# A change to a kernel

A Trainium2 kernel in Tile for eight cores. Each change is traced through the code before it is run; then its result is given, and at the end why.

## The inputs

From the reference program:

~~~python
kernel_name = 'mk_adaln_d1_jaxref_r4_b2df3d'
~~~

The reference program's inputs, by name, type and shape, before any split over the cores:

~~~text
L0_attn_x: bfloat16 [2, 2048, 256]
L0_attn_Wq: bfloat16 [256, 256]
L0_attn_bq: bfloat16 [256]
L0_attn_Aq: bfloat16 [8, 256]
L0_attn_Bq: bfloat16 [256, 8]
L0_attn_Wk: bfloat16 [256, 256]
L0_attn_bk: bfloat16 [256]
L0_attn_Ak: bfloat16 [8, 256]
L0_attn_Bk: bfloat16 [256, 8]
L0_attn_Wv: bfloat16 [256, 256]
L0_attn_bv: bfloat16 [256]
L0_attn_Av: bfloat16 [8, 256]
L0_attn_Bv: bfloat16 [256, 8]
L0_attn_Wo: bfloat16 [256, 256]
L0_attn_bo: bfloat16 [256]
L0_attn_Ao: bfloat16 [8, 256]
L0_attn_Bo: bfloat16 [256, 8]
L0_ffn_gate_w: bfloat16 [8, 256]
L0_ffn_shared_gate: bfloat16 [512, 256]
L0_ffn_shared_up: bfloat16 [512, 256]
L0_ffn_shared_down: bfloat16 [256, 512]
L0_ffn_r_gate: bfloat16 [8, 512, 256]
L0_ffn_r_up: bfloat16 [8, 512, 256]
L0_ffn_r_down: bfloat16 [8, 256, 512]
L0_c: bfloat16 [2, 256]
L0_wmod: bfloat16 [256, 1536]
~~~

## The kernel

This version passes the check below.

~~~python
import numpy as np
import concourse.bass as bass
import concourse.tile as tile
from concourse import mybir
dt = mybir.dt
AF = mybir.ActivationFunctionType
OP = mybir.AluOpType
F32, F16, BF, I32 = dt.float32, dt.float16, dt.bfloat16, dt.int32
KAPPA = 3.6
EPS = 1e-5
SQRT_MAGIC = 532487669.0
NQ = 128
NB = 3
def input_shard_spec():
    return {"L0_attn_x": ("core_a", None, None), "L0_c": ("core_a", None)}
def _constants():
    c = np.zeros((128, 4 * 128 + 2), np.float32)
    c[:, 0:128] = np.eye(128)
    for r in range(4):
        a = 32 * r
        c[a : a + 16, 128 + a + 16] = 1.0
        c[a : a + 16, 256 + a : 256 + a + 16] = KAPPA * KAPPA
        c[a + 16, 384 + a : 384 + a + 32] = 1.0
        c[a + 16, 512] = 1.0
        c[a + 16, 513] = -1.0
    return c.astype(mybir.dt.np(BF))
def kernel(tc: tile.TileContext, ins: dict, outs: list) -> None:
    nc = tc.nc
    P = "L0_attn_"
    x_d = ins[P + "x"]
    out_d = outs[0]
    PS = bass.MemoryType.PSUM
    with (
        nc.allow_low_precision(reason="16-bit operands of matmuls"),
        tc.tile_pool(name="sb", bufs=1) as sb,
        tc.tile_pool(name="pp", bufs=4) as pp,
        tc.tile_pool(name="psS", bufs=2, space=PS) as psS,
        tc.tile_pool(name="psA", bufs=1, space=PS) as psA,
        tc.tile_pool(name="psM", bufs=1, space=PS) as psM,
    ):
        pro_cm = tc.tile_pool(name="pro", bufs=1)
        pro = pro_cm.__enter__()
        pid = nc.sync.partition_id()
        X = [pro.tile([128, 4, 256], BF, name=f"X{j}") for j in range(4)]
        for j in range(4):
            src = x_d[0, bass.ds(((pid + j) % 4) * 512, 512), :]
            nc.sync.dma_start(X[j][:], src.rearrange("(t p) d -> p t d", p=128))
        cc_ = pro.tile([128, 2], BF, name="cc_")
        nc.scalar.dma_start(cc_[:], ins["L0_c"][0, :].rearrange("(t p) -> p t", p=128))
        W = {n: pro.tile([128, 2, 256], BF, name="W" + n) for n in "kqvo"}
        def load_w(eng, n):
            eng.dma_start(W[n][:], ins[P + "W" + n][:, :].rearrange("(t p) c -> p t c", p=128))
        wmod = pro.tile([128, 2, 1536], BF, name="wmod")
        wm_src = ins["L0_wmod"][:, :].rearrange("(t p) c -> p t c", p=128)
        load_w(nc.scalar, "k")
        load_w(nc.scalar, "q")
        nc.scalar.dma_start(wmod[:, :, 0:512], wm_src[:, :, 0:512])
        nc.scalar.preload_act_table_set("exp_and_others")
        load_w(nc.sync, "v")
        nc.sync.dma_start(wmod[:, :, 512:1536], wm_src[:, :, 512:1536])
        load_w(nc.sync, "o")
        tab = sb.tile([128, 514], BF, name="tab")
        nc.gpsimd.dma_start(tab[:], nc.inline_tensor(_constants(), name="cst_tab")[:])
        idb, s1, kmask = tab[:, 0:128], tab[:, 128:256], tab[:, 256:384]
        A, B = {}, {}
        for n in "kqvo":
            A[n] = pro.tile([8, 256], BF, name="A" + n)
            B[n] = pro.tile([128, 2, 8], BF, name="B" + n)
        def load_ab(n):
            nc.gpsimd.dma_start(B[n][:], ins[P + "B" + n][:, :].rearrange("(t p) c -> p t c", p=128))
            nc.gpsimd.dma_start(A[n][:], ins[P + "A" + n][:, :])
        def row(n):
            t = pro.tile([1, 16, 32], BF, name="row" + n)
            nc.vector.memset(t[:], 0.0)
            nc.gpsimd.dma_start(t[:, :, 0:16], ins[P + n][:].rearrange("(o h d) -> o h d", o=1, d=16))
            return t[:].rearrange("o h d -> o (h d)")
        load_ab("k")
        load_ab("q")
        bq_row = row("bq")
        load_ab("v")
        load_ab("o")
        bv_row = row("bv")
        bo_bc = pro.tile([128, 256], BF, name="bo_bc")
        nc.gpsimd.dma_start(bo_bc[:], ins[P + "bo"][:].partition_broadcast(128))
        gwn = pro.tile([8, 256], BF, name="gwn")
        nc.gpsimd.dma_start(gwn[:], ins["L0_ffn_gate_w"][:, :])
        wgT = sb.tile([128, 2, 4608], BF, name="wgT")
        wuT = sb.tile([128, 2, 4608], BF, name="wuT")
        wdT = sb.tile([128, 4, 2304], BF, name="wdT")
        for dst, rn, sn in ((wgT, "r_gate", "shared_gate"), (wuT, "r_up", "shared_up")):
            nc.sync.dma_start_transpose(dst[:, :, 4096:4608], ins["L0_ffn_" + sn][:, :])
            nc.sync.dma_start_transpose(dst[:, :, 0:4096], ins["L0_ffn_" + rn][:, :, :].rearrange("e f h -> (e f) h"))
        nc.sync.dma_start_transpose(wdT[:, :, 2048:2304], ins["L0_ffn_shared_down"][:, :])
        nc.sync.dma_start_transpose(wdT[:, :, 0:2048], ins["L0_ffn_r_down"][:, :, :].rearrange("e h f -> (e h) f"))
        wkT = pro.tile([128, 2, 16, 32], F16, name="wkT")
        wqT = pro.tile([128, 2, 16, 32], F16, name="wqT")
        wks = pro.tile([128, 2, 16, 32], F16, name="wks")
        for t in (wkT, wqT, wks):
            nc.vector.memset(t[:], 0.0)
        ones = sb.tile([128, 128], BF, name="ones")
        nc.vector.memset(ones[:], 1.0)
        V = [sb.tile([128, 4, 16, 32], BF, name=f"V{j}") for j in range(4)]
        for j in range(4):
            nc.gpsimd.memset(V[j][:, :, :, 16:32], 0.0)
            nc.gpsimd.memset(V[j][:, :, :, 16:17], 1.0)
        mhalf = sb.tile([128, 4], F32, name="mhalf")
        nc.gpsimd.memset(mhalf[:], -0.5)
        id16 = sb.tile([128, 128], F16, name="id16")
        nc.vector.tensor_copy(id16[:], idb)
        sgn = sb.tile([128, 2], F32, name="sgn")
        nc.vector.tensor_copy(sgn[:], tab[:, 512:514])
        kone, qneg = sgn[:, 0:1], sgn[:, 1:2]
        selF = sb.tile([128, 128], F32, name="selF")
        th = pro.tile([128, 2], F32, name="th")
        nc.scalar.activation(th[:], cc_[:], AF.Tanh, scale=0.5)
        sc2 = pro.tile([128, 2], F16, name="sc2")
        nc.vector.scalar_tensor_tensor(out=sc2[:], in0=th[:], scalar=1.0, in1=cc_[:], op0=OP.add, op1=OP.mult)
        T2 = psS.tile([128, NB, 512], F32, name="T2", tag="S")
        def mod_cols(mp, ms):
            for k, m in enumerate(ms):
                for h in range(2):
                    for t in range(2):
                        nc.tensor.matmul(
                            mp[:, 2 * k + h : 2 * k + h + 1],
                            wmod[:, t, 256 * m + 128 * h : 256 * m + 128 * h + 128],
                            sc2[:, t : t + 1],
                            start=(t == 0),
                            stop=(t == 1),
                            skip_group_check=True,
                        )
        mod_cols(T2[:, 1, :], (0, 1))
        sa = sb.tile([128, 2], F32, name="sa")
        ca1 = sb.tile([128, 2], F32, name="ca1")
        ca2 = sb.tile([128, 2], F32, name="ca2")
        nc.vector.tensor_scalar(out=sa[:], in0=T2[:, 1, 0:2], scalar1=0.5, scalar2=None, op0=OP.mult)
        nc.vector.tensor_scalar(out=ca1[:], in0=T2[:, 1, 2:4], scalar1=0.5, scalar2=1.0, op0=OP.mult, op1=OP.add)
        nc.vector.tensor_mul(ca2[:], ca1[:], ca1[:])
        def lora_bt(n, bp):
            for t in range(2):
                nc.tensor.matmul(bp[:, 128 * t : 128 * t + 128], B[n][:, t, :], idb, start=True, stop=True, skip_group_check=True)
            bt = pro.tile([8, 256], BF, name="bt" + n)
            nc.vector.tensor_scalar(out=bt[:], in0=bp, scalar1=2.0, scalar2=None, op0=OP.mult)
            return bt
        def wT(n, bt, o):
            for cc in range(2):
                for ot in range(2):
                    oo = o[:, cc, 128 * ot : 128 * ot + 128]
                    nc.tensor.matmul(oo, W[n][:, ot, 128 * cc : 128 * cc + 128], idb, start=True, stop=False, skip_group_check=True)
                    nc.tensor.matmul(oo, A[n][:, 128 * cc : 128 * cc + 128], bt[:, 128 * ot : 128 * ot + 128], start=False, stop=True, skip_group_check=True)
        T1 = psS.tile([128, NB, 512], F32, name="T1", tag="S")
        btk = lora_bt("k", T1[0:8, 0, 0:256])
        btq = lora_bt("q", T1[0:8, 0, 256:512])
        wpk = T1[:, 1, :].rearrange("p (c o) -> p c o", c=2)
        wpq = T1[:, 2, :].rearrange("p (c o) -> p c o", c=2)
        wT("k", btk, wpk)
        wT("q", btq, wpq)
        nc.vector.tensor_copy(wkT[:, :, :, 0:16], wpk.rearrange("p c (h d) -> p c h d", d=16))
        for cc in range(2):
            nc.scalar.activation(
                wks[:, cc, :, 0:16], wpk[:, cc, :].rearrange("p (h d) -> p h d", d=16), AF.Copy, scale=ca2[:, cc : cc + 1]
            )
        nc.vector.tensor_copy(wqT[:, :, :, 0:16], wpq.rearrange("p c (h d) -> p c h d", d=16))
        gm = pro.tile([128, 4, 128], F16, name="gm")
        gp = T2[:, 0, :].rearrange("p (g m) -> p g m", g=4)
        for g in range(4):
            for cc in range(2):
                nc.tensor.matmul(
                    gp[:, g, :],
                    wkT[:, cc, 4 * g : 4 * g + 4, :].rearrange("p h d -> p (h d)"),
                    wks[:, cc, 4 * g : 4 * g + 4, :].rearrange("p h d -> p (h d)"),
                    start=(cc == 0),
                    stop=(cc == 1),
                    skip_group_check=True,
                )
        nc.vector.tensor_mul(gm[:], gp, kmask.rearrange("p (o m) -> p o m", o=1).to_broadcast([128, 4, 128]))
        st = pro.tile([128, 16, 6], F32, name="st")
        mv = pro.tile([128, 16, 2], F32, name="mv")
        rs = pro.tile([128, 16], F32, name="rs")
        nm = pro.tile([128, 16], F32, name="nm")
        z = pro.tile([128, 16, 256], F16, name="z")
        hT = [pro.tile([128, 2, 512], F16, name=f"hT{j}") for j in range(4)]
        def stats(t):
            nc.vector.bn_stats(st[:, t, :], X[t // 4][:, t % 4, :])
            nc.vector.bn_aggr(mv[:, t, :], st[:, t, :])
        def rstd(t0, t1):
            nc.gpsimd.tensor_scalar(out=rs[:, t0:t1], in0=mv[:, t0:t1, 1], scalar1=EPS, scalar2=None, op0=OP.add)
            nc.gpsimd.tensor_tensor(out=rs[:, t0:t1], in0=rs[:, t0:t1], in1=mhalf[:, 0 : t1 - t0], op=OP.pow)
            nc.gpsimd.tensor_scalar(out=nm[:, t0:t1], in0=mv[:, t0:t1, 0], scalar1=-1.0, scalar2=None, op0=OP.mult)
            nc.gpsimd.tensor_mul(nm[:, t0:t1], nm[:, t0:t1], rs[:, t0:t1])
        def norm(t, eng):
            xt = X[t // 4][:, t % 4, :]
            if eng == "act":
                nc.scalar.activation(z[:, t, :], xt, AF.Identity, scale=rs[:, t : t + 1], bias=nm[:, t : t + 1])
            else:
                nc.gpsimd.tensor_scalar(
                    out=z[:, t, :], in0=xt, scalar1=rs[:, t : t + 1], scalar2=nm[:, t : t + 1], op0=OP.mult, op1=OP.add
                )
        def flip(t, tp):
            for cc in range(2):
                nc.tensor.transpose(tp[:, cc, 128 * (t % 4) : 128 * (t % 4) + 128], z[:, t, 128 * cc : 128 * cc + 128], id16[:])
        def modulate(j, tp, a, b, act):
            for cc in range(2):
                if act:
                    nc.scalar.activation(hT[j][:, cc, a:b], tp[:, cc, a:b], AF.Identity, scale=ca1[:, cc : cc + 1], bias=sa[:, cc : cc + 1])
                else:
                    nc.vector.tensor_scalar(
                        out=hT[j][:, cc, a:b], in0=tp[:, cc, a:b], scalar1=ca1[:, cc : cc + 1], scalar2=sa[:, cc : cc + 1], op0=OP.mult, op1=OP.add
                    )
        kT = [[sb.tile([128, 512], F16, name=f"kT{g}_{j}") for j in range(4)] for g in range(4)]
        qT = [sb.tile([128, 4, NQ], F16, name=f"qT{c}") for c in range(4)]
        def hw(w, cc, g):
            return w[:, cc, 4 * g : 4 * g + 4, :].rearrange("p h d -> p (h d)")
        def proj_q(c):
            qp = psM.tile([128, 4, NQ], F32, name="qp", tag="m")
            for g in range(4):
                for cc in range(2):
                    nc.tensor.matmul(qp[:, g, :], hw(wqT, cc, g), hT[0][:, cc, NQ * c : NQ * c + NQ], start=(cc == 0), stop=False, skip_group_check=True)
                nc.tensor.matmul(qp[:, g, :], bq_row[:, 128 * g : 128 * g + 128], ones[0:1, 0:NQ], start=False, stop=True, skip_group_check=True)
            qq = pro.tile([128, 4, NQ], F16, name="qq", bufs=2)
            nc.vector.tensor_scalar(out=qq[:], in0=qp[:], scalar1=0.25, scalar2=None, op0=OP.mult)
            yield
            gq = psM.tile([128, 4, NQ], F32, name="gq", tag="m")
            for g in range(4):
                nc.tensor.matmul(gq[:, g, :], gm[:, g, :], qq[:, g, :], start=True, stop=True, skip_group_check=True)
            tq = pro.tile([128, 4, NQ], BF, name="tq", bufs=2)
            nc.vector.tensor_mul(tq[:], gq[:], qq[:])
            yield
            uq = psM.tile([128, 4, NQ], F32, name="uq", tag="m")
            nc.tensor.matmul(uq[:], s1, tq[:], start=True, stop=True)
            mm = pro.tile([128, 4, NQ], F32, name="mm", bufs=2)
            nc.vector.tensor_scalar(
                out=mm[:].bitcast(I32), in0=uq[:].bitcast(I32), scalar1=0.5, scalar2=SQRT_MAGIC, op0=OP.mult, op1=OP.add
            )
            nc.vector.scalar_tensor_tensor(out=qT[c][:], in0=mm[:], scalar=qneg, in1=qq[:], op0=OP.mult, op1=OP.add)
            yield
        def k_mm(o, g, j):
            for cc in range(2):
                nc.tensor.matmul(o, hw(wkT, cc, g), hT[j][:, cc, :], start=(cc == 0), stop=(cc == 1), skip_group_check=True)
        def k_out(o, g, j, act):
            if act:
                nc.scalar.activation(kT[g][j][:], o, AF.Identity, bias=kone)
            else:
                nc.vector.tensor_scalar(out=kT[g][j][:], in0=o, scalar1=kone, scalar2=None, op0=OP.add)
        def v_mm(o, t):
            for cc in range(2):
                nc.tensor.matmul(o, hT[t // 4][:, cc, 128 * (t % 4) : 128 * (t % 4) + 128], wvT[:, cc, :], start=(cc == 0), stop=(cc == 1), skip_group_check=True)
        def v_out(o, t, act):
            dst = V[t // 4][:, t % 4 : t % 4 + 2, :, 0:16]
            src = o.rearrange("p (t h d) -> p t h d", t=2, d=16)
            if act:
                nc.scalar.copy(dst, src)
            else:
                nc.vector.tensor_copy(dst, src)
        tp0 = psA.tile([128, 2, 512], F16, name="tp0", tag="av", padded_shape=[128, 2, 512])
        stats(0)
        rstd(0, 1)
        norm(0, "act")
        flip(0, tp0)
        modulate(0, tp0, 0, 128, False)
        for t in range(1, 4):
            stats(t)
        rstd(1, 4)
        for t in range(1, 4):
            norm(t, "act" if t != 2 else "pool")
            flip(t, tp0)
        modulate(0, tp0, 128, 512, True)
        T3 = psS.tile([128, NB, 512], F32, name="T3", tag="S")
        for g in range(3):
            k_mm(T3[:, g, :], g, 0)
        k_out(T3[:, 0, :], 0, 0, True)
        k_out(T3[:, 1, :], 1, 0, True)
        k_out(T3[:, 2, :], 2, 0, True)
        for _ in proj_q(0):
            pass
        T4 = psS.tile([128, NB, 512], F32, name="T4", tag="S")
        k_mm(T4[:, 0, :], 3, 0)
        k_out(T4[:, 0, :], 3, 0, False)
        wvT = pro.tile([128, 2, 256], F16, name="wvT")
        btv = lora_bt("v", T4[0:8, 1, 0:256])
        wpv = T4[:, 2, :].rearrange("p (c o) -> p c o", c=2)
        wT("v", btv, wpv)
        nc.vector.tensor_copy(wvT[:], wpv)
        nc.gpsimd.tensor_copy(selF[:], tab[:, 384:512])
        def v_pair(t):
            vp = psM.tile([128, 512], F32, name="vp", tag="m")
            v_mm(vp[:, 0:256], t)
            v_mm(vp[:, 256:512], t + 1)
            v_out(vp[:], t, False)
        v_pair(0)
        v_pair(2)
        done = {0}
        def block(j):
            for t in range(4 * j, 4 * j + 4):
                stats(t)
            rstd(4 * j, 4 * j + 4)
            for t in range(4 * j, 4 * j + 4):
                norm(t, "pool")
            yield
            tp = psM.tile([128, 2, 512], F16, name="tp", tag="m", padded_shape=[128, 2, 512])
            for t in range(4 * j, 4 * j + 4):
                flip(t, tp)
            modulate(j, tp, 0, 512, False)
            yield
            for g in range(4):
                kp = psM.tile([128, 512], F32, name="kp", tag="m")
                k_mm(kp[:], g, j)
                k_out(kp[:], g, j, False)
                yield
            for t in (4 * j, 4 * j + 2):
                v_pair(t)
                yield
            done.add(j)
        ga_bc = sb.tile([128, 256], F32, name="ga_bc")
        gb_bc = sb.tile([128, 256], F32, name="gb_bc")
        woT = sb.tile([128, 4, 256], F16, name="woT")
        xr = sb.tile([128, 4, 256], F32, name="xr")
        gwT = sb.tile([128, 2, 8], BF, name="gwT")
        sbm = sb.tile([128, 2], F32, name="sbm")
        cb1 = sb.tile([128, 2], F32, name="cb1")
        iota = sb.tile([128, 8], F32, name="iota")
        for e in range(8):
            nc.gpsimd.memset(iota[:, e : e + 1], float(e))
        def gate_bc(dst, m, half):
            g_ = psM.tile([128, 256], F32, name="g_", tag="m")
            for t in range(2):
                nc.tensor.matmul(
                    g_[:], sc2[:, t : t + 1].to_broadcast([128, 128]), wmod[:, t, 256 * m : 256 * m + 256], start=(t == 0), stop=(t == 1)
                )
            gv = pro.tile([128, 256], F32, name="gv", bufs=2)
            nc.vector.tensor_scalar(out=gv[:], in0=g_[:], scalar1=0.5, scalar2=None, op0=OP.mult)
            sg = pro.tile([128, 256], F32, name="sg", bufs=2)
            one = 0.5 if half else 1.0
            nc.gpsimd.tensor_scalar(out=sg[:], in0=gv[:], scalar1=0.0, scalar2=2.0 * one, op0=OP.is_ge, op1=OP.mult)
            ng = pro.tile([128, 256], F32, name="ng", bufs=2)
            nc.vector.tensor_scalar(out=ng[:], in0=gv[:], scalar1=-1.0, scalar2=0.25, op0=OP.mult, op1=OP.max)
            nc.vector.tensor_tensor(out=ng[:], in0=gv[:], in1=ng[:], op=OP.max)
            nc.vector.scalar_tensor_tensor(out=dst[:], in0=sg[:], scalar=-one, in1=ng[:], op0=OP.add, op1=OP.mult)
        def late():
            mp2 = psM.tile([128, 512], F32, name="mp2", tag="m")
            mod_cols(mp2[:, 0:4], (3, 4))
            nc.vector.tensor_scalar(out=sbm[:], in0=mp2[:, 0:2], scalar1=0.5, scalar2=None, op0=OP.mult)
            nc.vector.tensor_scalar(out=cb1[:], in0=mp2[:, 2:4], scalar1=0.5, scalar2=1.0, op0=OP.mult, op1=OP.add)
            yield
            gate_bc(ga_bc, 2, False)
            yield
            gate_bc(gb_bc, 5, True)
            yield
            Wop = pro.tile([128, 2, 16, 32], BF, name="Wop")
            nc.gpsimd.memset(Wop[:], 0.0)
            nc.gpsimd.tensor_copy(Wop[:, :, :, 0:16], W["o"][:].rearrange("p t (h d) -> p t h d", d=16))
            Aop = pro.tile([8, 16, 32], BF, name="Aop")
            nc.gpsimd.memset(Aop[:], 0.0)
            nc.gpsimd.tensor_copy(Aop[:, :, 0:16], A["o"][:].rearrange("p (h d) -> p h d", d=16))
            bpo = psM.tile([8, 256], F32, name="bpo", tag="m")
            bto = lora_bt("o", bpo[:])
            yield
            for g0 in (0, 2):
                op_ = psM.tile([128, 2, 256], F32, name="op_", tag="m")
                for g in (g0, g0 + 1):
                    for ot in range(2):
                        o = op_[:, g - g0, 128 * ot : 128 * ot + 128]
                        nc.tensor.matmul(o, Wop[:, ot, 4 * g : 4 * g + 4, :].rearrange("p h d -> p (h d)"), idb, start=True, stop=False, skip_group_check=True)
                        nc.tensor.matmul(
                            o, Aop[:, 4 * g : 4 * g + 4, :].rearrange("p h d -> p (h d)"), bto[:, 128 * ot : 128 * ot + 128],
                            start=False, stop=True, skip_group_check=True,
                        )
                nc.vector.tensor_mul(woT[:, g0 : g0 + 2, :], op_[:], ga_bc[:].rearrange("p (o c) -> p o c", o=1).to_broadcast([128, 2, 256]))
                yield
            bvp = psM.tile([128, 4], F32, name="bvp", tag="m")
            for g in range(4):
                nc.tensor.matmul(bvp[:, g : g + 1], bv_row[:, 128 * g : 128 * g + 128], ones[0:1, 0:1], start=True, stop=True, skip_group_check=True)
            bvc = pro.tile([128, 4], F16, name="bvc")
            nc.vector.tensor_copy(bvc[:], bvp[:])
            yield
            bop = psM.tile([128, 256], F32, name="bop", tag="m")
            for g in range(4):
                nc.tensor.matmul(bop[:], bvc[:, g : g + 1].to_broadcast([128, 128]), woT[:, g, :], start=(g == 0), stop=(g == 3))
            gbo = pro.tile([128, 256], F32, name="gbo")
            nc.vector.tensor_mul(gbo[:], ga_bc[:], bo_bc[:])
            nc.vector.tensor_add(gbo[:], gbo[:], bop[:])
            for t in range(4):
                nc.gpsimd.tensor_add(xr[:, t, :], X[0][:, t, :], gbo[:])
            yield
            for cc in range(2):
                gwp = psM.tile([128, 8], BF, name="gwp", tag="m")
                nc.tensor.transpose(gwp[:], gwn[:, 128 * cc : 128 * cc + 128], idb[0:8, 0:8])
                nc.vector.tensor_copy(gwT[:, cc, :], gwp[:])
            yield
        bg = [block(1), block(2), block(3), proj_q(1), late(), proj_q(2), proj_q(3)]
        def step(k=1):
            for _ in range(k):
                while bg:
                    try:
                        next(bg[0])
                        break
                    except StopIteration:
                        bg.pop(0)
        def mps(shape, dtype, name, wide):
            if wide:
                esz = 2 if dtype in (F16, BF) else 4
                pool, tag = mps.rot[mps.i % 2]
                mps.i += 1
                pad = [shape[0], 2048 * (NB if tag == "S" else 1) // esz]
            else:
                pool, tag, pad = psM, "m", None
            return pool, tag, pad
        def post(c, On, wk, wide):
            nq = NQ
            def ptile(shape, dtype, name):
                if wide:
                    n = int(np.prod(shape[1:]))
                    esz = 2 if dtype in (F16, BF) else 4
                    t = psS.tile([128, NB * 2048 // esz], dtype, name=name, tag="S")
                    ap = t[0 : shape[0], 0:n]
                    if len(shape) == 3:
                        ap = ap.rearrange("p (a b) -> p a b", a=shape[1])
                    return ap
                return psM.tile(shape, dtype, name=name, tag="m")[:]
            ap = ptile([128, 256], F32, "ap")
            for g in range(4):
                nc.tensor.matmul(ap, On[g][:], woT[:, g, :], start=(g == 0), stop=(g == 3))
            x1 = wk.tile([128, 256], F32, name="x1")
            nc.vector.tensor_add(x1[:], ap, xr[:, c, :])
            yield
            s2 = wk.tile([128, 6], F32, name="s2")
            m2 = wk.tile([128, 2], F32, name="m2")
            r2 = wk.tile([128, 1], F32, name="r2")
            nc.vector.bn_stats(s2[:], x1[:])
            nc.vector.bn_aggr(m2[:], s2[:])
            nc.gpsimd.tensor_scalar(out=r2[:], in0=m2[:, 1:2], scalar1=EPS, scalar2=None, op0=OP.add)
            nc.gpsimd.tensor_tensor(out=r2[:], in0=r2[:], in1=mhalf[:, 0:1], op=OP.pow)
            z2 = wk.tile([128, 256], F16, name="z2")
            nc.vector.tensor_scalar(out=z2[:], in0=x1[:], scalar1=m2[:, 0:1], scalar2=r2[:, 0:1], op0=OP.subtract, op1=OP.mult)
            yield
            tp2 = ptile([128, 2, 128], F16, "tp2")
            h2T = wk.tile([128, 2, nq], F16, name="h2T")
            for cc in range(2):
                nc.tensor.transpose(tp2[:, cc, :], z2[:, 128 * cc : 128 * cc + 128], id16[:])
            for cc in range(2):
                nc.vector.tensor_scalar(
                    out=h2T[:, cc, :], in0=tp2[:, cc, :], scalar1=cb1[:, cc : cc + 1], scalar2=sbm[:, cc : cc + 1], op0=OP.mult, op1=OP.add
                )
            yield
            lp = ptile([128, 8], F32, "lp")
            for cc in range(2):
                nc.tensor.matmul(lp, h2T[:, cc, :], gwT[:, cc, :], start=(cc == 0), stop=(cc == 1))
            lg = wk.tile([128, 8], F32, name="lg")
            nc.vector.tensor_copy(lg[:], lp)
            m8 = wk.tile([128, 8], F32, name="m8")
            nc.vector.max(m8[:], lg[:])
            i8 = wk.tile([128, 8], dt.uint32, name="i8")
            nc.vector.max_index(i8[:], m8[:], lg[:])
            i1 = wk.tile([128, 1], F32, name="i1")
            nc.vector.tensor_copy(i1[:], i8[:, 0:1])
            w9 = wk.tile([128, 9], F16, name="w9")
            nc.vector.tensor_scalar(out=w9[:, 0:8], in0=iota[:], scalar1=i1[:, 0:1], scalar2=None, op0=OP.is_equal)
            sg1 = wk.tile([128, 1], F32, name="sg1")
            nc.scalar.activation(sg1[:], m8[:, 0:1], AF.Tanh, scale=0.5)
            nc.vector.tensor_scalar(out=w9[:, 8:9], in0=sg1[:], scalar1=0.5, scalar2=0.5, op0=OP.mult, op1=OP.add)
            yield
            Ar = wk.tile([128, 4, nq], BF, name="Ar")
            As = wk.tile([128, 4, nq], BF, name="As")
            def silu(gu, Ad, f0):
                t_ = wk.tile([128, 2, nq], F32, name="t_")
                nc.scalar.activation(t_[:], gu[:, 0:2, :], AF.Tanh, scale=0.5)
                gs = wk.tile([128, 2, nq], F32, name="gs")
                nc.vector.scalar_tensor_tensor(out=gs[:], in0=t_[:], scalar=1.0, in1=gu[:, 0:2, :], op0=OP.add, op1=OP.mult)
                nc.vector.tensor_mul(Ad[:, f0 : f0 + 2, :], gs[:], gu[:, 2:4, :])
            for f0 in (0, 2):
                gu = ptile([128, 4, nq], F32, "gu")
                for k, wt in ((0, wgT), (1, wuT)):
                    for ft in (f0, f0 + 1):
                        for cc in range(2):
                            nc.tensor.matmul(
                                gu[:, 2 * k + ft - f0, :], wt[:, cc, 4096 + 128 * ft : 4096 + 128 * ft + 128], h2T[:, cc, :],
                                start=(cc == 0), stop=(cc == 1), skip_group_check=True,
                            )
                silu(gu, As, f0)
                yield
            M = wk.tile([128, 9, nq], F16, name="M")
            order = [8] + list(range(8))
            for e0 in range(0, 9, 4):
                es = order[e0 : e0 + 4]
                bp_ = ptile([128, 4, nq], F32, "bp_")
                for k, e in enumerate(es):
                    nc.tensor.matmul(bp_[:, k, :], w9[:, e : e + 1].to_broadcast([128, 128]), id16[:], start=True, stop=True, skip_group_check=True)
                if e0 == 0:
                    nc.vector.tensor_copy(M[:, 8, :], bp_[:, 0, :])
                    nc.vector.tensor_copy(M[:, 0:3, :], bp_[:, 1:4, :])
                else:
                    nc.vector.tensor_copy(M[:, es[0] : es[-1] + 1, :], bp_[:, 0 : len(es), :])
                yield
            xs = wk.tile([128, 2, nq], F16, name="xs")
            nc.vector.tensor_mul(xs[:], h2T[:], M[:, 8:9, :].to_broadcast([128, 2, nq]))
            xe = wk.tile([128, 8, 2, nq], F16, name="xe")
            for e in range(8):
                nc.vector.tensor_mul(xe[:, e], xs[:], M[:, e : e + 1, :].to_broadcast([128, 2, nq]))
                if e % 4 == 3:
                    yield
            for f0 in (0, 2):
                gu = ptile([128, 4, nq], F32, "gu")
                for k, wt in ((0, wgT), (1, wuT)):
                    for ft in (f0, f0 + 1):
                        for e in range(8):
                            for cc in range(2):
                                nc.tensor.matmul(
                                    gu[:, 2 * k + ft - f0, :], wt[:, cc, 512 * e + 128 * ft : 512 * e + 128 * ft + 128], xe[:, e, cc, :],
                                    start=(e == 0 and cc == 0), stop=(e == 7 and cc == 1), skip_group_check=True,
                                )
                            if e % 4 == 3:
                                yield
                silu(gu, Ar, f0)
                yield
            Ae = wk.tile([128, 8, 4, nq], BF, name="Ae")
            for e in range(8):
                nc.vector.tensor_mul(Ae[:, e], Ar[:], M[:, e : e + 1, :].to_broadcast([128, 4, nq]))
                if e % 2:
                    yield
            yp = ptile([128, 256], F32, "yp")
            for ft in range(4):
                nc.tensor.matmul(yp, As[:, ft, :], wdT[:, ft, 2048:2304], start=(ft == 0), stop=False, skip_group_check=True)
            for e in range(8):
                for ft in range(4):
                    nc.tensor.matmul(yp, Ae[:, e, ft, :], wdT[:, ft, 256 * e : 256 * e + 256], start=False, stop=(e == 7 and ft == 3), skip_group_check=True)
                yield
            t1 = wk.tile([128, 256], F32, name="t1")
            nc.vector.tensor_mul(t1[:], yp, gb_bc[:])
            mine = wk.tile([128, 256], BF, name="mine")
            nc.vector.tensor_add(mine[:], t1[:], x1[:])
            gather(c, mine, wk)
            yield
        ov = out_d[:, :, :].rearrange("b (i k p) d -> p (b i) k d", i=4, k=4, p=128)
        def gather(c, mine, wk):
            every = wk.tile([128, 8, 256], BF, name="every")
            with tc.collective(replica_groups=[list(range(8))], shared_outs=[every[:]], sems=1) as cc:
                (recv,) = cc.sems
                cc.remote_dma_broadcast_einops(every[:], mine[:], remote_sem=recv, repeat="R p f -> S p R f")
                cc.wait_inc(recv, 16, acquire=[every[:]])
            for h in range(2):
                eng = nc.sync if h == 0 else nc.scalar
                if c < 3:
                    eng = nc.sync
                eng.dma_start(ov[:, 4 * h : 4 * h + 4, c, :], every[:, 4 * h : 4 * h + 4, :])
        pend = []
        def attend(c, units, wk, av, On, steps):
            def finish(g):
                osb = wk.tile([128, NQ], F32, name="osb", bufs=4)
                nc.vector.tensor_copy(osb[:], av[:, g, :])
                yield
                dp = psM.tile([128, NQ], F32, name="dp", tag="m")
                nc.tensor.matmul(dp[:], selF[:], osb[:], start=True, stop=True)
                rec = wk.tile([128, NQ], F32, name="rec")
                nc.vector.reciprocal(rec[:], dp[:])
                on = wk.tile([128, NQ], F16, name="on", bufs=8)
                nc.vector.tensor_mul(on[:], osb[:], rec[:])
                On[g] = on
                yield
            seen = {}
            def flush(Pt, us):
                for n, (g, j, r) in enumerate(us):
                    for kk in range(4):
                        first = r not in seen if c == 0 else (j == 0 and kk == 0)
                        seen[r] = 1
                        nc.tensor.matmul(
                            av[32 * r : 32 * r + 32, g, :],
                            V[j][:, kk, 4 * g + r, :],
                            Pt[:, n, kk * NQ : (kk + 1) * NQ],
                            start=first,
                            stop=(j == 3 and kk == 3),
                            tile_position=(0, 32 * r),
                            skip_group_check=True,
                        )
                    if j == 3 and r == 3:
                        f = finish(g)
                        next(f)
                        bg.insert(0, f)
            for i in range(0, len(units), NB):
                us = units[i : i + NB]
                for (g, j, r) in us:
                    while j not in done:
                        step(1)
                S = psS.tile([128, NB, 512], F32, name="S", tag="S")
                for kk in range(4):
                    for n, (g, j, r) in enumerate(us):
                        nc.tensor.matmul(
                            S[:, n, kk * NQ : (kk + 1) * NQ],
                            kT[g][j][32 * r : 32 * r + 17, kk * 128 : (kk + 1) * 128],
                            qT[c][32 * r : 32 * r + 17, g, :],
                            start=True,
                            stop=True,
                            tile_position=(32 * r, 0),
                            skip_group_check=True,
                        )
                Pt = pp.tile([128, NB, 512], BF, name="Pt")
                nc.scalar.activation(Pt[:, 0 : len(us), :], S[:, 0 : len(us), :], AF.Exp)
                pend.append((flush, Pt, us))
                if len(pend) > 1:
                    f, a, b = pend.pop(0)
                    f(a, b)
                step(steps)
        by_block = [(g, j, r) for j in range(4) for g in range(4) for r in range(4)]
        by_group = [(g, j, r) for g in range(4) for j in range(4) for r in range(4)]
        wk_cm = wk = None
        for c in range(4):
            av = psA.tile([128, 4, NQ], F32, name="av", tag="av")
            On = {}
            if c == 0:
                w0_cm = tc.tile_pool(name="w0", bufs=2)
                w0 = w0_cm.__enter__()
                attend(0, by_block, w0, av, On, 2)
            else:
                attend(c, by_group, wk, av, On, 2)
            while pend:
                f, a, b = pend.pop(0)
                f(a, b)
            if c == 0:
                step(10000)
                on0 = {}
                for g in range(4):
                    on0[g] = sb.tile([128, NQ], F16, name=f"on0_{g}")
                    nc.gpsimd.tensor_copy(on0[g][:], On[g][:])
                On = on0
                w0_cm.__exit__(None, None, None)
                pro_cm.__exit__(None, None, None)
                wk_cm = tc.tile_pool(name="wk", bufs=2, reuse_waits="tile")
                wk = wk_cm.__enter__()
            bg.append(post(c, On, wk, c == 3))
        step(10000)
        wk_cm.__exit__(None, None, None)
~~~

## The check

Each version is built for the chip and then run in the instruction-level simulator with its race detector on. The run must end, and the outputs must be finite and agree with the reference within bounds. A version can fail by a data race, a semaphore race, a deadlock, NaN or inf, wrong values, a read of memory that it has not written, or a refusal by the build. The simulator fills memory that was never written with NaN and refuses most reads of bytes that still belong to an earlier tile. Tile gives a tile its slot at its first write; tiles of one tag take their slots in the order in which the code first writes them, while other ready work may be reordered; a deadlock over slots is found when the kernel is built.

## Change 1, to the kernel above

~~~diff
--- before.py
+++ after.py
@@ -30,8 +30,10 @@
     x_d = ins[P + "x"]
     out_d = outs[0]
     PS = bass.MemoryType.PSUM
+    ET = mybir.EngineType
     with (
         nc.allow_low_precision(reason="16-bit operands of matmuls"),
+        tc.manual_schedule(),
         tc.tile_pool(name="sb", bufs=1) as sb,
         tc.tile_pool(name="pp", bufs=4) as pp,
         tc.tile_pool(name="psS", bufs=2, space=PS) as psS,
@@ -42,48 +44,59 @@
         pro = pro_cm.__enter__()
         pid = nc.sync.partition_id()
         X = [pro.tile([128, 4, 256], BF, name=f"X{j}") for j in range(4)]
-        for j in range(4):
+        W = {n: pro.tile([128, 2, 256], BF, name="W" + n) for n in "kqvo"}
+        A = {n: pro.tile([8, 256], BF, name="A" + n) for n in "kqvo"}
+        B = {n: pro.tile([128, 2, 8], BF, name="B" + n) for n in "kqvo"}
+        def load_x(j):
             src = x_d[0, bass.ds(((pid + j) % 4) * 512, 512), :]
             nc.sync.dma_start(X[j][:], src.rearrange("(t p) d -> p t d", p=128))
+        def load_w(eng, n):
+            eng.dma_start(W[n][:], ins[P + "W" + n][:, :].rearrange("(t p) c -> p t c", p=128))
+        def load_a(eng, n):
+            eng.dma_start(A[n][:], ins[P + "A" + n][:, :])
+        def load_b(eng, n):
+            eng.dma_start(B[n][:], ins[P + "B" + n][:, :].rearrange("(t p) c -> p t c", p=128))
+        wmod = pro.tile([128, 2, 1536], BF, name="wmod")
+        wm_src = ins["L0_wmod"][:, :].rearrange("(t p) c -> p t c", p=128)
+        rows = {}
+        for n in ("bq", "bv"):
+            rows[n] = pro.tile([1, 16, 32], BF, name="row" + n)
+            nc.vector.memset(rows[n][:], 0.0)
+        def load_row(n):
+            nc.gpsimd.dma_start(rows[n][:, :, 0:16], ins[P + n][:].rearrange("(o h d) -> o h d", o=1, d=16))
+        tab = sb.tile([128, 514], BF, name="tab")
+        nc.gpsimd.dma_start(tab[:], nc.inline_tensor(_constants(), name="cst_tab")[:])
+        idb, s1, kmask = tab[:, 0:128], tab[:, 128:256], tab[:, 256:384]
+        load_x(0)
+        load_w(nc.scalar, "k")
         cc_ = pro.tile([128, 2], BF, name="cc_")
         nc.scalar.dma_start(cc_[:], ins["L0_c"][0, :].rearrange("(t p) -> p t", p=128))
-        W = {n: pro.tile([128, 2, 256], BF, name="W" + n) for n in "kqvo"}
-        def load_w(eng, n):
-            eng.dma_start(W[n][:], ins[P + "W" + n][:, :].rearrange("(t p) c -> p t c", p=128))
-        wmod = pro.tile([128, 2, 1536], BF, name="wmod")
-        wm_src = ins["L0_wmod"][:, :].rearrange("(t p) c -> p t c", p=128)
-        load_w(nc.scalar, "k")
+        load_b(nc.sync, "k")
+        load_b(nc.sync, "q")
+        load_a(nc.gpsimd, "k")
+        load_a(nc.gpsimd, "q")
         load_w(nc.scalar, "q")
         nc.scalar.dma_start(wmod[:, :, 0:512], wm_src[:, :, 0:512])
         nc.scalar.preload_act_table_set("exp_and_others")
+        load_x(1)
         load_w(nc.sync, "v")
+        load_row("bq")
+        load_b(nc.gpsimd, "v")
+        load_a(nc.gpsimd, "v")
+        load_x(2)
+        load_x(3)
         nc.sync.dma_start(wmod[:, :, 512:1536], wm_src[:, :, 512:1536])
         load_w(nc.sync, "o")
-        tab = sb.tile([128, 514], BF, name="tab")
-        nc.gpsimd.dma_start(tab[:], nc.inline_tensor(_constants(), name="cst_tab")[:])
-        idb, s1, kmask = tab[:, 0:128], tab[:, 128:256], tab[:, 256:384]
-        A, B = {}, {}
-        for n in "kqvo":
-            A[n] = pro.tile([8, 256], BF, name="A" + n)
-            B[n] = pro.tile([128, 2, 8], BF, name="B" + n)
-        def load_ab(n):
-            nc.gpsimd.dma_start(B[n][:], ins[P + "B" + n][:, :].rearrange("(t p) c -> p t c", p=128))
-            nc.gpsimd.dma_start(A[n][:], ins[P + "A" + n][:, :])
-        def row(n):
-            t = pro.tile([1, 16, 32], BF, name="row" + n)
-            nc.vector.memset(t[:], 0.0)
-            nc.gpsimd.dma_start(t[:, :, 0:16], ins[P + n][:].rearrange("(o h d) -> o h d", o=1, d=16))
-            return t[:].rearrange("o h d -> o (h d)")
-        load_ab("k")
-        load_ab("q")
-        bq_row = row("bq")
-        load_ab("v")
-        load_ab("o")
-        bv_row = row("bv")
+        bq_row = rows["bq"][:].rearrange("o h d -> o (h d)")
+        bv_row = rows["bv"][:].rearrange("o h d -> o (h d)")
         bo_bc = pro.tile([128, 256], BF, name="bo_bc")
-        nc.gpsimd.dma_start(bo_bc[:], ins[P + "bo"][:].partition_broadcast(128))
         gwn = pro.tile([8, 256], BF, name="gwn")
-        nc.gpsimd.dma_start(gwn[:], ins["L0_ffn_gate_w"][:, :])
+        def load_rest():
+            load_b(nc.gpsimd, "o")
+            load_a(nc.gpsimd, "o")
+            load_row("bv")
+            nc.gpsimd.dma_start(bo_bc[:], ins[P + "bo"][:].partition_broadcast(128))
+            nc.gpsimd.dma_start(gwn[:], ins["L0_ffn_gate_w"][:, :])
         wgT = sb.tile([128, 2, 4608], BF, name="wgT")
         wuT = sb.tile([128, 2, 4608], BF, name="wuT")
         wdT = sb.tile([128, 4, 2304], BF, name="wdT")
@@ -100,9 +113,10 @@
         ones = sb.tile([128, 128], BF, name="ones")
         nc.vector.memset(ones[:], 1.0)
         V = [sb.tile([128, 4, 16, 32], BF, name=f"V{j}") for j in range(4)]
-        for j in range(4):
-            nc.gpsimd.memset(V[j][:, :, :, 16:32], 0.0)
-            nc.gpsimd.memset(V[j][:, :, :, 16:17], 1.0)
+        def v_pad(j, eng):
+            eng.memset(V[j][:, :, :, 16:32], 0.0)
+            eng.memset(V[j][:, :, :, 16:17], 1.0)
+        v_pad(0, nc.gpsimd)
         mhalf = sb.tile([128, 4], F32, name="mhalf")
         nc.gpsimd.memset(mhalf[:], -0.5)
         id16 = sb.tile([128, 128], F16, name="id16")
@@ -112,10 +126,10 @@
         kone, qneg = sgn[:, 0:1], sgn[:, 1:2]
         selF = sb.tile([128, 128], F32, name="selF")
         th = pro.tile([128, 2], F32, name="th")
-        nc.scalar.activation(th[:], cc_[:], AF.Tanh, scale=0.5)
         sc2 = pro.tile([128, 2], F16, name="sc2")
-        nc.vector.scalar_tensor_tensor(out=sc2[:], in0=th[:], scalar=1.0, in1=cc_[:], op0=OP.add, op1=OP.mult)
-        T2 = psS.tile([128, NB, 512], F32, name="T2", tag="S")
+        sa = sb.tile([128, 2], F32, name="sa")
+        ca1 = sb.tile([128, 2], F32, name="ca1")
+        ca2 = sb.tile([128, 2], F32, name="ca2")
         def mod_cols(mp, ms):
             for k, m in enumerate(ms):
                 for h in range(2):
@@ -128,13 +142,6 @@
                             stop=(t == 1),
                             skip_group_check=True,
                         )
-        mod_cols(T2[:, 1, :], (0, 1))
-        sa = sb.tile([128, 2], F32, name="sa")
-        ca1 = sb.tile([128, 2], F32, name="ca1")
-        ca2 = sb.tile([128, 2], F32, name="ca2")
-        nc.vector.tensor_scalar(out=sa[:], in0=T2[:, 1, 0:2], scalar1=0.5, scalar2=None, op0=OP.mult)
-        nc.vector.tensor_scalar(out=ca1[:], in0=T2[:, 1, 2:4], scalar1=0.5, scalar2=1.0, op0=OP.mult, op1=OP.add)
-        nc.vector.tensor_mul(ca2[:], ca1[:], ca1[:])
         def lora_bt(n, bp):
             for t in range(2):
                 nc.tensor.matmul(bp[:, 128 * t : 128 * t + 128], B[n][:, t, :], idb, start=True, stop=True, skip_group_check=True)
@@ -147,32 +154,7 @@
                     oo = o[:, cc, 128 * ot : 128 * ot + 128]
                     nc.tensor.matmul(oo, W[n][:, ot, 128 * cc : 128 * cc + 128], idb, start=True, stop=False, skip_group_check=True)
                     nc.tensor.matmul(oo, A[n][:, 128 * cc : 128 * cc + 128], bt[:, 128 * ot : 128 * ot + 128], start=False, stop=True, skip_group_check=True)
-        T1 = psS.tile([128, NB, 512], F32, name="T1", tag="S")
-        btk = lora_bt("k", T1[0:8, 0, 0:256])
-        btq = lora_bt("q", T1[0:8, 0, 256:512])
-        wpk = T1[:, 1, :].rearrange("p (c o) -> p c o", c=2)
-        wpq = T1[:, 2, :].rearrange("p (c o) -> p c o", c=2)
-        wT("k", btk, wpk)
-        wT("q", btq, wpq)
-        nc.vector.tensor_copy(wkT[:, :, :, 0:16], wpk.rearrange("p c (h d) -> p c h d", d=16))
-        for cc in range(2):
-            nc.scalar.activation(
-                wks[:, cc, :, 0:16], wpk[:, cc, :].rearrange("p (h d) -> p h d", d=16), AF.Copy, scale=ca2[:, cc : cc + 1]
-            )
-        nc.vector.tensor_copy(wqT[:, :, :, 0:16], wpq.rearrange("p c (h d) -> p c h d", d=16))
         gm = pro.tile([128, 4, 128], F16, name="gm")
-        gp = T2[:, 0, :].rearrange("p (g m) -> p g m", g=4)
-        for g in range(4):
-            for cc in range(2):
-                nc.tensor.matmul(
-                    gp[:, g, :],
-                    wkT[:, cc, 4 * g : 4 * g + 4, :].rearrange("p h d -> p (h d)"),
-                    wks[:, cc, 4 * g : 4 * g + 4, :].rearrange("p h d -> p (h d)"),
-                    start=(cc == 0),
-                    stop=(cc == 1),
-                    skip_group_check=True,
-                )
-        nc.vector.tensor_mul(gm[:], gp, kmask.rearrange("p (o m) -> p o m", o=1).to_broadcast([128, 4, 128]))
         st = pro.tile([128, 16, 6], F32, name="st")
         mv = pro.tile([128, 16, 2], F32, name="mv")
         rs = pro.tile([128, 16], F32, name="rs")
@@ -251,41 +233,74 @@
                 nc.scalar.copy(dst, src)
             else:
                 nc.vector.tensor_copy(dst, src)
+        T1 = psS.tile([128, NB, 512], F32, name="T1", tag="S")
+        T2 = psS.tile([128, NB, 512], F32, name="T2", tag="S")
         tp0 = psA.tile([128, 2, 512], F16, name="tp0", tag="av", padded_shape=[128, 2, 512])
+        nc.scalar.activation(th[:], cc_[:], AF.Tanh, scale=0.5)
+        nc.vector.scalar_tensor_tensor(out=sc2[:], in0=th[:], scalar=1.0, in1=cc_[:], op0=OP.add, op1=OP.mult)
         stats(0)
-        rstd(0, 1)
+        btk = lora_bt("k", T1[0:8, 0, 0:256])
+        stats(1)
+        rstd(0, 2)
+        wpk = T1[:, 1, :].rearrange("p (c o) -> p c o", c=2)
+        wpq = T1[:, 2, :].rearrange("p (c o) -> p c o", c=2)
+        wT("k", btk, wpk)
+        mod_cols(T2[:, 1, :], (0, 1))
         norm(0, "act")
+        nc.vector.tensor_copy(wkT[:, :, :, 0:16], wpk.rearrange("p c (h d) -> p c h d", d=16))
+        nc.vector.tensor_scalar(out=ca1[:], in0=T2[:, 1, 2:4], scalar1=0.5, scalar2=1.0, op0=OP.mult, op1=OP.add)
+        nc.vector.tensor_scalar(out=sa[:], in0=T2[:, 1, 0:2], scalar1=0.5, scalar2=None, op0=OP.mult)
+        nc.vector.tensor_mul(ca2[:], ca1[:], ca1[:])
+        stats(2)
+        btq = lora_bt("q", T2[0:8, 2, 0:256])
+        wT("q", btq, wpq)
         flip(0, tp0)
+        nc.vector.tensor_copy(wqT[:, :, :, 0:16], wpq.rearrange("p c (h d) -> p c h d", d=16))
+        stats(3)
+        rstd(2, 4)
+        for cc in range(2):
+            nc.scalar.activation(
+                wks[:, cc, :, 0:16], wpk[:, cc, :].rearrange("p (h d) -> p h d", d=16), AF.Copy, scale=ca2[:, cc : cc + 1]
+            )
         modulate(0, tp0, 0, 128, False)
+        gp = T2[:, 0, :].rearrange("p (g m) -> p g m", g=4)
+        for g in range(4):
+            for cc in range(2):
+                nc.tensor.matmul(gp[:, g, :], hw(wkT, cc, g), hw(wks, cc, g), start=(cc == 0), stop=(cc == 1), skip_group_check=True)
+        q0 = proj_q(0)
+        norm(1, "act")
+        norm(2, "act")
+        norm(3, "act")
+        next(q0)
+        nc.vector.tensor_mul(gm[:], gp, kmask.rearrange("p (o m) -> p o m", o=1).to_broadcast([128, 4, 128]))
         for t in range(1, 4):
-            stats(t)
-        rstd(1, 4)
-        for t in range(1, 4):
-            norm(t, "act" if t != 2 else "pool")
             flip(t, tp0)
         modulate(0, tp0, 128, 512, True)
+        next(q0)
         T3 = psS.tile([128, NB, 512], F32, name="T3", tag="S")
         for g in range(3):
             k_mm(T3[:, g, :], g, 0)
         k_out(T3[:, 0, :], 0, 0, True)
         k_out(T3[:, 1, :], 1, 0, True)
-        k_out(T3[:, 2, :], 2, 0, True)
-        for _ in proj_q(0):
-            pass
-        T4 = psS.tile([128, NB, 512], F32, name="T4", tag="S")
-        k_mm(T4[:, 0, :], 3, 0)
-        k_out(T4[:, 0, :], 3, 0, False)
+        next(q0)
         wvT = pro.tile([128, 2, 256], F16, name="wvT")
-        btv = lora_bt("v", T4[0:8, 1, 0:256])
-        wpv = T4[:, 2, :].rearrange("p (c o) -> p c o", c=2)
-        wT("v", btv, wpv)
-        nc.vector.tensor_copy(wvT[:], wpv)
-        nc.gpsimd.tensor_copy(selF[:], tab[:, 384:512])
+        def wv_prep():
+            T4 = psS.tile([128, NB, 512], F32, name="T4", tag="S")
+            k_mm(T4[:, 0, :], 3, 0)
+            btv = lora_bt("v", T4[0:8, 1, 0:256])
+            wpv = T4[:, 2, :].rearrange("p (c o) -> p c o", c=2)
+            wT("v", btv, wpv)
+            k_out(T3[:, 2, :], 2, 0, False)
+            k_out(T4[:, 0, :], 3, 0, False)
+            nc.vector.tensor_copy(wvT[:], wpv)
+            v_pad(1, nc.gpsimd)
+            nc.gpsimd.tensor_copy(selF[:], tab[:, 384:512])
         def v_pair(t):
             vp = psM.tile([128, 512], F32, name="vp", tag="m")
             v_mm(vp[:, 0:256], t)
             v_mm(vp[:, 256:512], t + 1)
             v_out(vp[:], t, False)
+        wv_prep()
         v_pair(0)
         v_pair(2)
         done = {0}
@@ -295,6 +310,10 @@
             rstd(4 * j, 4 * j + 4)
             for t in range(4 * j, 4 * j + 4):
                 norm(t, "pool")
+            if j == 1:
+                load_rest()
+            if j < 3:
+                v_pad(j + 1, nc.gpsimd)
             yield
             tp = psM.tile([128, 2, 512], F16, name="tp", tag="m", padded_shape=[128, 2, 512])
             for t in range(4 * j, 4 * j + 4):
@@ -318,8 +337,6 @@
         sbm = sb.tile([128, 2], F32, name="sbm")
         cb1 = sb.tile([128, 2], F32, name="cb1")
         iota = sb.tile([128, 8], F32, name="iota")
-        for e in range(8):
-            nc.gpsimd.memset(iota[:, e : e + 1], float(e))
         def gate_bc(dst, m, half):
             g_ = psM.tile([128, 256], F32, name="g_", tag="m")
             for t in range(2):
@@ -336,6 +353,8 @@
             nc.vector.tensor_tensor(out=ng[:], in0=gv[:], in1=ng[:], op=OP.max)
             nc.vector.scalar_tensor_tensor(out=dst[:], in0=sg[:], scalar=-one, in1=ng[:], op0=OP.add, op1=OP.mult)
         def late():
+            for e in range(8):
+                nc.gpsimd.memset(iota[:, e : e + 1], float(e))
             mp2 = psM.tile([128, 512], F32, name="mp2", tag="m")
             mod_cols(mp2[:, 0:4], (3, 4))
             nc.vector.tensor_scalar(out=sbm[:], in0=mp2[:, 0:2], scalar1=0.5, scalar2=None, op0=OP.mult)
~~~

### Trace

1. Hunks in the diff's order.
   - `ET` is set; `tc.manual_schedule()` is entered around the whole body.
   - The loads become helpers in a new order: X, W, A, B, rows bq/bv, `tab`. `load_rest` defers Bo, Ao, bv, `bo_bc` and `gwn`.
   - `v_pad(j, eng)` replaces the V memset loop.
   - The early prologue (tanh, `mod_cols`, `lora_bt`, `wT`, `gp`) is removed and rewritten interleaved below. It uses T1 and T2 (tag "S"), tp0 (tag "av") and `proj_q(0)` advanced by hand (tag "m").
   - `btq` moves from T1 bank 0 to T2 bank 2. `wv_prep` holds T4, the third T3 evacuation, `v_pad(1)` and `selF`.
   - `block(1)` calls `load_rest`; blocks 1 and 2 call `v_pad(j + 1)`. The `iota` memsets move into `late()`.

2. Does every moved read still have an earlier write? `rows[n]` is memset before `load_row("bq")`, and bq is loaded before `q0` reads `bq_row`. `load_row("bv")`, `bo_bc`, `gwn`, Ao and Bo are loaded in `block(1)`, which precedes `late()` in `bg`. `iota` is written at the first `late()` step and read only in `post`. V[0] is padded at the start, V[1] in `wv_prep`, V[2] in `block(1)` and V[3] in `block(2)`; `flush` reads V[j] only after j is in `done`. Every read has its writer.

3. Statistics: `rstd(0, 2)` follows `stats(0)` and `stats(1)`; `rstd(2, 4)` follows `stats(2)` and `stats(3)`; `norm(1..3)` comes later. `mhalf[:, 0:2]` lies inside four columns. `ca1`, `sa` and `ca2` are written before `wks` and `modulate` read them. Nothing is unwritten here.

4. PSUM groups in the prologue. T1 bank 0 holds the k LoRA product, bank 1 `wpk`, bank 2 `wpq`. T2 bank 1 holds `mod_cols`, bank 2 the q LoRA product, bank 0 `gp`. The Trainium skill's PSUM page says a first matmul clears the bits of the whole bank in its quadrants, so could one group break another? In `wT` each start is followed at once by its accumulating partner; `mod_cols` and `gp` close each pair before the next opens. No two groups are open in one bank.

5. Slots of the prologue in program order. T3 needs T1's slot; T1's last readers (`wqT` copy and `wks`) stand earlier. T4 needs T2's slot; the last reader, `tensor_mul(gm[:], gp, ...)`, stands earlier. `T3[:, 2, :]` is still read after T4 is written, but the two hold different slots. For "m" (one slot), each `q0` stage evacuates its tile before yielding: qp into `qq`, gq into `tq`, uq into `mm`. This part runs in order.

6. What does the new context do to the rest? By its name, `manual_schedule` leaves the schedule to the code, so each engine's stream follows the written order. Its definition is not printed. The passing version let other ready work be reordered around a tile waiting for its slot. So the question becomes whether, in written order, any "m" tile is first written while the previous "m" tile still has work after it.

7. `block`, `late` and `gate_bc` finish each "m" tile before yielding: tp, kp, vp, mp2, g_, bpo, op_, bvp, bop and gwp are all read within the same step. `post` differs. Its routed `gu` loop has `if e % 4 == 3: yield` while `gu` is still accumulating, and `yp` yields after every expert.

8. Yields of `post(0)`, which is not wide, so its tiles are `psM ... tag="m"`, and `psM` has `bufs=1`. 1 ap; 2 z2; 3 h2T; 4 w9; 5 and 6 shared gu; 7, 8, 9 M; 10 and 11 xe; 12 the routed `gu` after e = 3 of ft = 0; 13 to 19 still inside that `gu`; 20 after `silu`. The second routed `gu` occupies 21 to 28 and is read before 29.

9. Run `attend(1)`. `step(10000)` has emptied `bg`, so it holds only `post(0)`. There are 64 units in threes: 22 trips, each with `step(2)`. `flush` lags one trip. For `by_group`, unit 15 is (0, 3, 3), in chunk 5, flushed in trip 6. Trips 0 to 5 make 12 advances, so `post(0)` rests at yield 12: `gu` has four experts' matmuls for ft = 0 and nothing has read it.

10. Trip 6: `flush` reaches `if j == 3 and r == 3`, runs `f = finish(g)` and `next(f)` (the osb copy), then `bg.insert(0, f)`. The first `step` therefore resumes `finish(0)`, not `post(0)`: `dp = psM.tile([128, NQ], F32, name="dp", tag="m")`, then `nc.tensor.matmul(dp[:], selF[:], osb[:], ...)`. That first write needs the single "m" slot held by `gu`.

11. `gu` can be released only after its remaining matmuls and the reads in `silu`. Those matmuls are written after the `dp` matmul and are also on TensorE. In written order the `dp` matmul waits for the release and the release waits for matmuls behind it. Could TensorE pass it? The Trainium skill's TensorE page says only weight loads are pulled ahead; matmuls stay in program order. The cycle closes.

12. Did the earlier version meet this? Its trace has the same interleaving, but its scheduler could hold `dp` back and issue the rest of `gu` first. The change removes that freedom and leaves the yields in place.

13. Remaining places: the deferred loads and V pads use legal engines on SBUF. `v_pad` writes columns 16:32 while `v_out` writes 0:16, with tracked dependencies. The wide `post(3)` starts after attention ends, and no `finish` is inserted once its `gu` is open.

14. Weighing: the prologue rewrite appears sound. The slot cycle at trip 6 of `attend(1)` follows from the counts whenever written order is kept, and it is found when slots are allotted at build. The one uncertainty is the unseen definition of `manual_schedule`. The forecast is a deadlock over the "m" slot between `dp` and the half-built `gu`.

Verdict before the run: it deadlocks (chance of passing: 13 in 100).

### Result

The version deadlocked.

~~~text
concourse.bass_interp.DeadlockException: Deadlock detected!
Tile dp_1653 (needed by I-1654, InstMatmult from kernel.py::570) is waiting for a slot of tag 'm' of pool 'psM' (bufs=1); all of that tag's slots are held by gu_1615.
If the tiles on a line above must be live at the same time, raise bufs= for their tag or give some of them another tag.
Core 0, ins I-1656, InstReciprocal from kernel.py::572 deadlocked waiting for instruction I-1654, InstMatmult from kernel.py::570 to complete in instruction I-1656
Core 0, ins I-1658, InstTensorTensor from kernel.py::574 deadlocked waiting for instruction I-1656, InstReciprocal from kernel.py::572 to complete in instruction I-1658
Core 0, ins I-1659, InstMatmult from kernel.py::525 deadlocked waiting for instruction I-1654, InstMatmult from kernel.py::570 to start in instruction I-1659
Core 0, ins I-1660, InstMatmult from kernel.py::525 deadlocked waiting for instruction I-1659, InstMatmult from kernel.py::525 to start in instruction I-1660
Core 0, ins I-1661, InstMatmult from kernel.py::525 deadlocked waiting for instruction I-1660, InstMatmult from kernel.py::525 to start in instruction I-1661
Core 0, ins I-1666, InstMatmult from kernel.py::525 deadlocked waiting for instruction I-1665, InstMatmult from
~~~

## Trying a fix

Steps 10 and 11 found it: dp_1653, first written by I-1654, wants the only 'm' slot of psM, held by gu_1615, and matmul I-1659 waits for I-1654 to start. A repair can take dp off 'm'; tag 'S' has slots already drained.

~~~diff
--- before.py
+++ after.py
@@ -567,8 +567,8 @@
                 nc.vector.tensor_copy(osb[:], av[:, g, :])
                 yield
-                dp = psM.tile([128, NQ], F32, name="dp", tag="m")
-                nc.tensor.matmul(dp[:], selF[:], osb[:], start=True, stop=True)
+                dp = psS.tile([128, NB * 512], F32, name="dp", tag="S")
+                nc.tensor.matmul(dp[:, 0:NQ], selF[:], osb[:], start=True, stop=True)
                 rec = wk.tile([128, NQ], F32, name="rec")
-                nc.vector.reciprocal(rec[:], dp[:])
+                nc.vector.reciprocal(rec[:], dp[:, 0:NQ])
                 on = wk.tile([128, NQ], F16, name="on", bufs=8)
                 nc.vector.tensor_mul(on[:], osb[:], rec[:])
~~~

Every earlier S tile has its Exp written before `step` resumes `finish`, and dp is read before the next S tile, so both slots are released by earlier code. This also covers `yp`, which stays open over yields. PSUM stays at eight banks, since dp fits the three-bank slot. The remaining risk is a second fault under written order, perhaps in the collective or the reused pool space, which the deadlock hid. Chance of passing: 85 in 100.

The patched version passed the check.

The run confirms that `dp` may leave tag "m"; the patched version was not run on a chip. The patch cures the fault for the check. Its cost is that `dp` now occupies one of the two slots of tag "S", so the next `S` must wait for the reads of `dp` or for the `Exp` of the `S` before it. Marking the open yields of `post` is another place to mend. "Every earlier S tile has its Exp" is false: the prologue's `T1` to `T4` have none and are evacuated by other earlier reads.

## Why change 1 failed

The deciding rule is one slot plus fixed order: a tile's first write must not wait for a slot whose holder has a later use that itself stands behind that write, in the same engine's order or through data. Here the remaining `gu` matmuls stand behind the `dp` matmul on TensorE. It comes from the code and the message. The same interleaving stands in the original kernel, where the scheduler could place the ready `gu` matmuls ahead of the waiting `dp`.

On a chip. The build stops while the instructions are being ordered, so no program exists and nothing reaches a chip.

The trace in hindsight. The forecast was right, by the real cause. Steps 8 to 11 decided it, and their counts hold. Step 1's list follows the order of definition, while the first load written is that of `tab`, which has no helper.

Step 6 rested on the unprinted definition of `manual_schedule`; the message's "to start" waits between matmuls settle it for TensorE, where the cycle closes.

Step 7 named `yp` as well, but no collision with it was counted. By the same count, with `dp` on "m" (not run), `finish(1)` would meet the second `gu` at advance 21 and `finish(3)` an unread `yp` at advance 41, while `finish(2)` at advance 30 would find the slot free. In the patched version `dp` no longer asks for that slot, so none of these can arise.

To carry over. When a change fixes instruction order to the written order, check every generator that yields while open tiles hold all the slots of a tag (here the one slot of "m"), and list what other code can first write a tile of that tag before the generator resumes. It is a deadlock where the uses that would free the slot stand behind that write.
